# A change to a kernel

A Trainium2 kernel in raw Bass. Each change is traced through the code before it is run; then its result is given, and at the end why.

## The inputs

From the reference program:

~~~python
kernel_name = 'mk_seq_postln_d2_jaxref_r8_812db2'
~~~

The reference program's inputs, by name, type and shape:

~~~text
L0_attn_x: float32 [4, 512, 512]
L0_attn_wq: float32 [512, 4096]
L0_attn_wk: float32 [512, 1024]
L0_attn_wv: float32 [512, 1024]
L0_attn_wo: float32 [4096, 512]
L0_ffn_w12: float32 [1024, 512]
L0_ffn_b12: float32 [1024]
L0_ffn_w3: float32 [512, 512]
L0_ffn_b3: float32 [512]
L1_attn_w_attn: float32 [512, 1536]
L1_attn_b_attn: float32 [1536]
L1_attn_w_proj: float32 [512, 512]
L1_attn_b_proj: float32 [512]
L1_ffn_w12: float32 [1024, 512]
L1_ffn_b12: float32 [1024]
L1_ffn_w3: float32 [512, 512]
L1_ffn_b3: float32 [512]
~~~

## The kernel

This version passes the check below. Parts that the changes do not touch are left out, as marked.

~~~python
import numpy as np
import concourse.bass as bass
from concourse import mybir
from contextlib import ExitStack
P = 128
BATCH, SEQ, HID = 4, 512, 512
U = 2
HALVES = BATCH // U
TT = SEQ // P
HC = HID // P
GROUPS, QH, HD = 8, 4, 128
L0_SCALE = float(HD) ** -0.5
STEPS = GROUPS * U
H1, D1 = 32, 16
CH = HID // P
HPC = P // D1
TRI = TT * (TT + 1) // 2
# ... lines 18 to 21 left out
def build(nc, x, wq, wkv, wo, w12, b12, w3, wc, battn, wproj, bias_rows, rope, mask0, rel, slopes, ident, headmask, out):
# ... lines 23 to 25 left out
    with ctx:
        def sb(name, shape, dt=f32):
            return ctx.enter_context(nc.sbuf_tensor(name, shape, dt))
        def sem(name):
            return ctx.enter_context(nc.semaphore(name))
        stage = sb("stage", [P, 2, 1024])
        w_h = {s: sb(f"w{s}_h", [P, HC * 512], f32r) for s in ("q0", "q1", "o", "kv")}
        w_l = {s: sb(f"w{s}_l", [P, HC * 512], f32r) for s in ("q0", "q1", "o", "kv")}
        xn = sb("xn", [P, U, TT, HID])
        xT_h = sb("xT_h", [P, U, HC, SEQ], f32r)
        xT_l = sb("xT_l", [P, U, HC, SEQ], f32r)
# ... lines 37 to 40 left out
        v_hl = sb("v_hl", [P, 2, 2, TT, P], f32r)
# ... lines 42 to 53 left out
        work = sb("work", [P, 5, 512])
# ... lines 55 to 58 left out
        ident_t = sb("ident_t", [P, P])
# ... lines 60 to 68 left out
        stats = sb("stats", [P, TT, 6])
        meanvar = sb("meanvar", [P, TT, 2])
        newton = sb("newton", [P, 4, TT])
        bank = [ctx.enter_context(nc.psum_tensor(f"bank{i}", [P, 512], f32)) for i in range(8)]
        A, S, T, O = bank[0:2], bank[2:4], bank[4:6], bank[6:8]
# ... lines 74 to 83 left out
        s_x = [sem(f"x_loaded{u}") for u in range(U)]
        s_store = [sem(f"out_stored{u}") for u in range(U)]
        s_bias = sem("bias_row_loaded")
        s_bias_used = sem("bias_row_used")
        s_biased = sem("residual_biased")
        s_ln = sem("layernorm_done")
        s_tr_done = sem("transposed_x")
        s_tr = [sem(f"xT_bank_full{i}") for i in range(2)]
        s_tr_h = sem("xT_high_done")
        s_xT = sem("xT_ready")
        s_tr_free = [sem(f"xT_bank_free{i}") for i in range(2)]
# ... lines 95 to 101 left out
        s_o_free = [sem(f"out_bank_free{i}") for i in range(2)]
# ... lines 103 to 125 left out
        s_d_free = [sem(f"ffn_down_bank_free{i}") for i in range(2)]
# ... lines 127 to 138 left out
        s1_exp = sem("l1_exp_done")
        s1_t = [sem(f"l1_transpose_bank_full{i}") for i in range(2)]
        s1_pT_h = sem("l1_pT_high_done")
        s1_pT = sem("l1_pT_ready")
# ... lines 143 to 148 stand in the diff
        s1_pr = sem("l1_proj_full")
        s1_pr_free = sem("l1_proj_used")
        c_dve = sem("vector_chain")
        N_CONST = 9
        s_seen = {e: sem(f"wait_passed_{e}") for e in ("dve", "pool", "pe")}
        def free(eng, s, uses):
            eng.wait_ge(s, uses + 1)
# ... lines 156 to 160 left out
        def _(sp):
            def load_x(hf, u):
                if hf > 0:
                    sp.wait_ge(s_store[u], 16 * hf)
                sp.dma_start(xn[:, u, :, :], x[hf * U + u]).then_inc(s_x[u], 16)
            def store(hf, u):
                sp.wait_ge(s_ln, hf * 8 + 7 + u)
                sp.dma_start(out[hf * U + u], xn[:, u, :, :]).then_inc(s_store[u], 16)
            def load(m, src, cols):
                for i in range(2):
                    free(sp, s_stage_free[i], m)
                    sp.dma_start(stage[:, i, 0:cols // 2], src[:, i * (cols // 2):(i + 1) * (cols // 2)]) \
                        .then_inc(s_stage[i], 16)
            def load_bias(k, row):
                free(sp, s_bias_used, k)
                sp.dma_start(bias_t[:, :], bias_rows[row]).then_inc(s_bias, 16)
            for s in (*s_stage_free, s_bias_used):
                sp.sem_inc(s, 1)
            sp.dma_start(ident_t[:, :], ident).then_inc(s_ident, 16)
# ... lines 180 to 186 left out
            for hf in range(HALVES):
# ... lines 188 to 217 left out
                for k in range(6):
                    load(m + 7 + k, wc[(2 + k) % CH], 1536)
# ... lines 220 to 222 left out
            for u in range(U):
                store(HALVES - 1, u)
            for u in range(U):
                sp.wait_ge(s_store[u], 16 * HALVES)
        @block.gpsimd
        def _(pool):
            def split(m, slot, fill, cols, also=()):
                free(pool, s_w_free[slot], fill)
                for name, val in also:
                    free(pool, s_w_free[name], val)
                key = {"kv0": "kv", "kv1": "kv", "m": "kv"}.get(slot, slot)
                off = 1024 if slot == "kv1" else 0
                for i in range(2):
# ... lines 236 to 238 left out
                    pool.sem_inc(s_seen["pool"], 1)
                    nc.gpsimd.tensor_copy(w_h[key][:, part], src).then_inc(s_split, 1)
                    pool.wait_ge(s_split, 2 * m + i + 1)
                    low = nc.gpsimd.tensor_tensor(w_l[key][:, part], src, word(w_h[key][:, part]), ALU.subtract)
                    low.then_inc(s_stage_free[i], 1)
# ... lines 244 to 259 stand in the diff
                f = {s: hf * FILLS[s] for s in FILLS}
                with pool.Fori(0, GROUPS // 2) as g2:
                    m = hf * SLABS + g2 * 6
                    for p in range(2):
# ... lines 264 to 269 left out
                split(m + 2, "o", f["o"] + 8, 2048)
                split(m + 3, "m", f["m"], 1536, also=[("kv0", f["kv0"] + 4), ("kv1", f["kv1"] + 4)])
                add_bias(hf, 0, 1)
# ... lines 273 to 280 stand in the diff
                add_bias(hf, 2, 3)
        def three(out_ap, ah, al, bh, bl, first=True, last=True, skip=False):
            nc.tensor.matmul(out_ap, ah, bh, start=first, stop=False, skip_group_check=skip)
            nc.tensor.matmul(out_ap, ah, bl, start=False, stop=False, skip_group_check=skip)
            return nc.tensor.matmul(out_ap, al, bh, start=False, stop=last, skip_group_check=skip)
        def project(out_ap, key, width, col, u, off=0):
            for c in range(HC):
                a = off + c * width + col
                last = three(out_ap, w_h[key][:, a:a + P], w_l[key][:, a:a + P],
                             xT_h[:, u, c, :], xT_l[:, u, c, :], c == 0, c == HC - 1)
            return last
        def down(out_ap, key, t):
            for c in range(4):
                last = three(out_ap, aT_h[:, c, t * P:(t + 1) * P], aT_l[:, c, t * P:(t + 1) * P],
                             w_h[key][:, c * 512:(c + 1) * 512], w_l[key][:, c * 512:(c + 1) * 512],
                             c == 0, c == 3)
            return last
        Q_BANK = ((1, 0), (1, 1), (0, 2), (1, 2))
# ... lines 299 to 303 left out
        def rows_use(c):
            return 5 * c + 8 if c + 1 < CH else 5 * CH - 1
        @block.tensor
        def _(pe):
            pe.wait_ge(s_ident, 16)
            def transpose_x(hf, st, u):
                if st == 0:
                    pe.wait_ge(s_x[u], hf * 16 + 16)
                else:
                    pe.wait_ge(s_ln, hf * 8 + (st - 1) * 2 + u + 1)
                for c in range(HC):
                    free(pe, s_tr_free[c % 2], (hf * 8 + st * 2 + u) * 2 + c // 2)
                    for t in range(TT):
                        last = nc.tensor.transpose(T[c % 2][:, t * P:(t + 1) * P], xn[:, u, t, c * P:(c + 1) * P],
                                                   ident_t[:, :])
# ... lines 319 to 324 stand in the diff
                def k():
                    pe.wait_ge(s_w[f"kv{p}"], hf * FILLS["kv0"] + g + 1)
                    free(pe, s_a_free[0], 3 * n)
                    project(A[0][:, :], "kv", 256, 0, u, off=1024 * p).then_inc(s_a[0], 1)
                def v():
                    free(pe, s_a_free[0], 3 * n + 1)
                    project(A[0][:, :], "kv", 256, P, u, off=1024 * p).then_inc(s_a[0], 1)
                def kv_used():
                    if u == 1:
                        pe.wait_ge(s_a[0], 3 * n + 2)
                        pe.sem_inc(s_w_free[f"kv{p}"], 1)
                def q(h):
                    if h == 0:
                        pe.wait_ge(s_w[f"q{p}"], hf * FILLS[f"q{p}"] + g + 1)
                    b, use = Q_BANK[h]
                    free(pe, s_a_free[b], 3 * n + use)
                    project(A[b][:, :], f"q{p}", 512, h * P, u).then_inc(s_a[b], 1)
                def q_used():
                    if u == 1:
                        pe.wait_ge(s_a[1], 3 * n + 3)
                        pe.sem_inc(s_w_free[f"q{p}"], 1)
                def scores(n, h, u):
# ... lines 347 to 349 left out
                    for i in range(TT):
                        if i % 2 == 0:
                            free(pe, s_s_free[i // 2], 4 * n + h)
                        lo = P if i == 0 else 0
                        k0 = (i - 1) * P + lo
                        last = three(S[i // 2][:, (i % 2) * 256 + lo:(i % 2) * 256 + 256],
                                     q_h[:, h % 2, i * P:(i + 1) * P], q_l[:, h % 2, i * P:(i + 1) * P],
                                     k_h[:, u, k0:(i + 1) * P], k_l[:, u, k0:(i + 1) * P])
                        if i % 2 == 1:
                            last.then_inc(s_s[i // 2], 1)
                def transposes(n, h):
                    pe.wait_ge(s_p, 4 * n + h + 1)
                    for b in range(2):
                        free(pe, s_t_free[b], (5 * n + h + (h > 0)) if b == 0 else (4 * n + h))
                        for k, (i, j) in enumerate(T_BLOCKS[b]):
                            c0 = (j - i + 1) * P
                            last = nc.tensor.transpose(T[b][:, k * P:(k + 1) * P],
                                                       probs[:, h % 2, i, c0:c0 + P], ident_t[:, :])
                        last.then_inc(s_t[b], 1)
                def v_transposes():
                    pe.wait_ge(s_vT, n + 1)
                    free(pe, s_t_free[0], 5 * n + 1)
                    for t in range(TT):
                        last = nc.tensor.transpose(T[0][:, t * P:(t + 1) * P], work[:, 4, t * P:(t + 1) * P],
                                                   ident_t[:, :])
                    last.then_inc(s_t[0], 1)
                def pv(n, h, u):
# ... lines 377 to 380 left out
                    free(pe, s_o_free[b], 4 * n + h // 2)
                    for j in range(TT):
                        w = 2 * P if j < 3 else P
                        seg = slice(j * 2 * P, j * 2 * P + w)
                        last = three(O[b][:, j * P:j * P + w], v_hl[:, u, 0, j, :], v_hl[:, u, 1, j, :],
                                     pT_h[:, h % 2, seg], pT_l[:, h % 2, seg], j == 0, j == 3, skip=True)
                    last.then_inc(s_o[b], 1)
                def wo_tile(n, t):
# ... lines 389 to 392 left out
                    free(pe, s_o_free[b], 4 * n + 2 + t // 2)
                    down(O[b][:, :], "o", t).then_inc(s_o[b], 1)
                def wo_used(n):
                    if ub == 1:
                        pe.wait_ge(s_o[1], 4 * n + 4)
                        pe.sem_inc(s_w_free["o"], 1)
                if front:
                    k()
                if back:
                    pv(n1, 1, ub)
                if front:
                    q(0)
                if back:
                    transposes(n1, 3)
                    pv(n1, 2, ub)
                if front:
                    v()
                    q(1)
                if back:
                    pv(n1, 3, ub)
                if front:
# ... lines 414 to 416 left out
                if back:
                    wo_tile(n1, 0)
                if front:
# ... lines 420 to 423 left out
                if back:
                    wo_tile(n1, 1)
                if front:
                    scores(n, 2, u)
                    v_transposes()
                    q(3)
                    transposes(n, 1)
                if back:
                    wo_tile(n1, 2)
                if front:
                    q_used()
                if back:
                    wo_tile(n1, 3)
                if front:
# ... lines 438 to 440 left out
                if back:
                    wo_used(n1)
            def ffn_up(hf, layer, u, ms):
                f = hf * 4 + layer * 2 + u
                pe.wait_ge(s_xT, (hf * 8 + (2 * layer + 1) * 2 + u) * 4 + 4)
                if layer == 1:
                    free(pe, s1_pr_free, hf * 8 + 8)
                for m in ms:
# ... lines 449 to 452 left out
                    free(pe, s_h_free[m % 2], 2 * f + m // 2)
# ... lines 454 to 456 left out
                    if m % 2 == 1 and u == 1:
                        pe.wait_ge(s_h[1], 2 * f + m // 2 + 1)
                        pe.sem_inc(s_w_free[key], 1)
            def ffn_down(hf, layer, u):
# ... lines 461 to 463 left out
                for t in range(TT):
                    free(pe, s_d_free[t % 2], 2 * f + t // 2)
                    down(O[t % 2][:, :], "o", t).then_inc(s_d[t % 2], 1)
                if u == 1:
                    pe.wait_ge(s_d[1], 2 * f + 2)
                    pe.sem_inc(s_w_free["o"], 1)
            def l1_batch(a0, hf, u):
                def project_chunk(c, col, width=384):
                    return project(O[c % 2][:, :], "q0" if c % 2 else "kv", width, col * P, u)
                def k(c):
                    slot = ("m", "q0")[c % 2]
                    pe.wait_ge(s_w[slot], hf * FILLS[slot] + u * 2 + (1, 6)[c % 2] + c // 2)
                    free(pe, s1_nat, a0 + max(c - 1, 0))
                    project_chunk(c, 1).then_inc(s1_prep, 1)
                def q(c):
                    pe.wait_ge(s1_raw, 3 * (a0 + c) + 1)
                    project_chunk(c, 0).then_inc(s1_prep, 1)
                def v(c):
                    pe.wait_ge(s1_raw, 3 * (a0 + c) + 2)
                    project_chunk(c, 2).then_inc(s1_prep, 1)
                def v_transposes(c):
                    pe.wait_ge(s1_raw, 3 * (a0 + c) + 3)
                    pe.sem_inc(s_w_free[("m", "q0")[c % 2]], 1)
                    for t in range(TT):
                        last = nc.tensor.transpose(O[c % 2][:, t * P:(t + 1) * P], work[:, 4, t * P:(t + 1) * P],
                                                   ident_t[:, :])
                    last.then_inc(s1_prep, 1)
                def reciprocal_rows(c):
                    b = O[(c + 1) % 2]
                    pe.wait_ge(s1_recip, a0 + c + 1)
# ... lines 494 to 500 stand in the diff
                def scores(H, i):
                    c, k = divmod(H, HPC)
                    par, r = divmod(k, 4)
                    if i == Q_ORDER[0] and k == 0:
                        pe.wait_ge(s1_k, a0 + c + 1)
                    if i == Q_ORDER[0] and r == 0:
                        pe.wait_ge(s1_q, 2 * (a0 + c) + par + 1)
                    if i == Q_ORDER[0] and H > 0:
                        pe.wait_ge(s1_exp, 4 * (a0 * HPC + H - 1) + 1)
# ... lines 510 to 514 left out
                def transposes(H, j):
                    Hg = a0 * HPC + H
# ... lines 517 to 520 left out
                    for i in range(j, TT):
                        p0 = (i * (i + 1) // 2 + j) * P
                        last = nc.tensor.transpose(T[j % 2][:, (i - j) * P:(i - j + 1) * P],
                                                   probs1[:, H % 2, p0:p0 + P], ident_t[:, :])
                    last.then_inc(s1_t[j % 2], 1)
                def pv(H, j):
                    c, k = divmod(H, HPC)
                    Hg = a0 * HPC + H
                    if j == 0:
                        pe.wait_ge(s1_vone, Hg + 2)
                        if k == 0:
                            free(pe, s1_rows, a0 + c)
# ... lines 533 to 535 left out
                    last = three(O[c % 2][:, j * P:512], vo[0][:, j, :], vo[1][:, j, :],
                                 pT1_h[:, off:off + w], pT1_l[:, off:off + w], k == 0 and j == 0,
                                 k == HPC - 1 and j == TT - 1, skip=True)
                    if j == TT - 1:
                        last.then_inc(s1_pv, 1)
# ... lines 541 to 543 left out
                v_transposes(0)
                free(pe, s1_pr_free, a0)
                for i in Q_ORDER:
                    scores(0, i)
                for H in range(H1):
                    c, k8 = divmod(H, HPC)
# ... lines 550 to 553 left out
                    if k8 == 0 and c:
# ... lines 555 to 557 left out
                    if H > 0:
                        pv(H - 1, 3)
                    transposes(H, 1)
                    if ahead:
# ... lines 562 to 569 stand in the diff
                            transposes(H, 3)
                        if H == H1 - 1 and j == 1:
                            reciprocal_rows(c)
                pv(H1 - 1, 3)
            for s in (*s_tr_free, *s_a_free, *s_s_free, *s_t_free, *s_o_free, *s_h_free, *s_d_free, s1_nat, s1_rows,
                      s1_pr_free, s1_pv, s1_pv):
                pe.sem_inc(s, 1)
            with pe.Fori(0, HALVES) as hf:
                n0 = hf * STEPS
                transpose_x(hf, 0, 0)
                pe.wait_ge(s_xT, hf * 32 + 4)
                def other_batch():
                    transpose_x(hf, 0, 1)
                    pe.wait_ge(s_xT, hf * 32 + 8)
# ... lines 584 to 586 left out
                l0_step(n0 + 3, hf, 0, 1, 1, True, True)
                with pe.Fori(1, GROUPS // 2) as g2:
                    for s in range(4):
                        l0_step(n0 + g2 * 4 + s, hf, g2, s // 2, s % 2, True, True)
# ... lines 591 to 597 stand in the diff
                    ffn_up(hf, layer, 1, (0, 1))
                    ffn_down(hf, layer, 0)
                    ffn_up(hf, layer, 1, (2, 3))
                    if layer == 0:
# ... lines 602 to 611 stand in the diff
                    for t in range(TT):
                        down(bank[t][:, :], "o", t).then_inc(s1_pr, 1)
                pe.wait_ge(s1_pr, hf * 8 + 8)
                pe.sem_inc(s_w_free["o"], 1)
                ffn(1)
        @block.scalar
        def _(act):
            def copy(dst, src):
                return nc.scalar.activation(dst, src, ACT.Copy)
            def transpose_x(hf, st, u):
                for c in range(HC):
                    act.wait_ge(s_tr[c % 2], (hf * 8 + st * 2 + u) * 2 + c // 2 + 1)
                    copy(xT_h[:, u, c, :], T[c % 2][:, :]).then_inc(s_tr_h, 1)
            def l0_step(n, u, front, back, between=None):
                n1 = n - 1 if back else None
                ub = 1 - u
                def swap(item):
                    b, use = (0, 0) if item == 0 else Q_BANK[item - 1]
                    sbuf = item % 2
                    sidx = (3 * n + item // 2) if sbuf == 0 else (2 * n + item // 2)
                    act.wait_ge(s_a[b], 3 * n + use + 1)
                    free(act, s_swap_free[sbuf], sidx)
                    copy(work[0:64, sbuf, :], A[b][64:128, :])
                    copy(work[64:128, sbuf, :], A[b][0:64, :]).then_inc(s_swap[sbuf], 1)
                def high(item):
                    dst = k_h[:, u, :] if item == 0 else q_h[:, (item - 1) % 2, :]
                    act.wait_ge(s_rot, 5 * n + item + 1)
                    copy(dst, work[:, 2 + item % 2, :]).then_inc(s_rot_h, 1)
                def v_copy():
                    act.wait_ge(s_a[0], 3 * n + 2)
                    copy(work[:, 4, :], A[0][:, :]).then_inc(s_vT, 1)
                    act.wait_ge(s_vT, n + 1)
                    act.sem_inc(s_a_free[0], 1)
                def exps(n, h):
                    for i in range(TT):
# ... lines 647 to 652 left out
                def pT_high(n, h):
                    for b in range(2):
                        act.wait_ge(s_t[b], (5 * n + 1 + h + (h > 0)) if b == 0 else (4 * n + h + 1))
                        w = len(T_BLOCKS[b]) * P
                        copy(pT_h[:, h % 2, b * 512:b * 512 + w], T[b][:, 0:w]).then_inc(s_pT_h, 1)
                def v_high():
                    act.wait_ge(s_t[0], 5 * n + 2)
                    copy(v_hl[:, u, 0, :, :], T[0][:, :].rearrange("p (t d) -> p t d", d=P)).then_inc(s_v_h, 1)
                def aT_high(n, h):
                    act.wait_ge(s_o[h % 2], 4 * n + h // 2 + 1)
                    copy(aT_h[:, h, :], O[h % 2][:, :]).then_inc(s_aT_h, 1)
                if front:
                    swap(0)
                    high(0)
                if back:
                    aT_high(n1, 1)
                if front:
                    swap(1)
                    high(1)
                if back:
                    pT_high(n1, 3)
                    aT_high(n1, 2)
                if front:
                    v_copy()
                    swap(2)
                if back:
                    aT_high(n1, 3)
                if front:
# ... lines 681 to 696 left out
            def ffn_tanh(hf, layer, u, m):
                f = hf * 4 + layer * 2 + u
                act.wait_ge(s_h[m % 2], 2 * f + m // 2 + 1)
                if m >= 2:
                    act.wait_ge(s_g, 4 * f + m - 1)
                nc.scalar.activation(work[:, m % 2, :], (A, S)[m % 2][0][:, :], ACT.Tanh, scale=0.5,
                                     bias=hb12_t[:, layer, m:m + 1]).then_inc(s_tanh, 1)
# ... lines 704 to 710 stand in the diff
                        act.wait_ge(s1_aT, a0 + max(c - 1, 0) + 1)
                    nc.scalar.activation(work[:, buf, :], O[c % 2][:, :], ACT.Identity,
                                         bias=battn_t[:, col * CH + c:col * CH + c + 1]).then_inc(s1_raw, 1)
                    act.wait_ge(s1_raw, 3 * (a0 + c) + k + 1)
                def k_prep(c):
                    raw(c, 0, 1, 3)
                    copy(k_h[:, c % 2, :], work[:, 3, :]).then_inc(s1_kh, 1)
                def q_prep(c):
                    raw(c, 1, 0, 2)
                def q_high(c, e):
                    nc.scalar.activation(q_h[:, e, :], work[:, 2, :], ACT.Copy,
# ... lines 722 to 724 left out
                def v_high(c):
                    act.wait_ge(s1_prep, 5 * a0 + prep_use(c) + 4)
                    act.wait_ge(s1_vone, HPC * (a0 + c) + 1)
                    copy(v_hl[:, 0, 0, :, :], O[c % 2][:, :].rearrange("p (t d) -> p t d", d=P)).then_inc(s1_vh, 1)
                def rows_copy(c):
                    act.wait_ge(s1_prep, 5 * a0 + rows_use(c) + 1)
                    if c == CH - 1:
                        act.wait_ge(s1_aT, a0 + c + 1)
                    copy(work[:, 4, :], O[(c + 1) % 2][:, :]).then_inc(s1_rows, 1)
                def aT_high(c):
                    act.wait_ge(s1_nat, a0 + c + 2)
                    copy(aT_h[:, c, :], work[:, 4, :]).then_inc(s1_aT_h, 1)
                def table(H):
# ... lines 738 to 740 left out
                    nc.scalar.activation(work[:, H % 2, :], rel_t[:, :], ACT.Copy,
                                         scale=slopes_t[:, h:h + 1]).then_inc(s1_tab, 1)
                def exp(H, i):
# ... lines 744 to 747 left out
                    act.wait_ge(s1_masked, 4 * (a0 * HPC + H) + Q_ORDER.index(i) + 1)
# ... lines 749 to 752 left out
                def pT_high(H, j):
                    off, w = PT_UNIT[j]
                    act.wait_ge(s1_t[j % 2], 2 * (a0 * HPC + H) + j // 2 + 1)
                    copy(pT1_h[:, off:off + w], T[j % 2][:, 0:w]).then_inc(s1_pT_h, 1)
# ... lines 757 to 766 left out
                for H in range(H1):
                    c, k8 = divmod(H, HPC)
                    ahead = H + 1 < H1
                    pT_high(H, 0)
                    if k8 == 0 and c:
# ... lines 772 to 776 left out
                        exp(H + 1, Q_ORDER[1])
                    pT_high(H, 2)
                    if ahead:
                        exp(H + 1, Q_ORDER[2])
# ... lines 781 to 786 stand in the diff
                        if k8 == 3:
                            q_prep(c + 1)
                            q_high(c + 1, 0)
                        if k8 == 4:
                            v_prep(c + 1)
                        if k8 == 6:
# ... lines 793 to 796 left out
                    if c + 1 < CH and k8 == 6:
# ... lines 798 to 800 left out
                aT_high(CH - 1)
            for s in s_swap_free:
                act.sem_inc(s, 1)
            with act.Fori(0, HALVES) as hf:
# ... lines 805 to 812 left out
                    for s in range(4):
                        l0_step(n0 + g2 * 4 + s, s % 2, True, True)
                l0_step(n0 + STEPS, 0, False, True)
# ... lines 816 to 822 stand in the diff
                    gated_high(f0, 0)
                    ffn_tanh(hf, layer, 0, 2)
                    gated_high(f0, 1)
# ... lines 826 to 833 left out
                    ffn_tanh(hf, layer, 1, 2)
                    ffn_tanh(hf, layer, 1, 3)
                    gated_high(f1, 2)
# ... lines 837 to 845 stand in the diff
            count = [0]
            def link(ins):
                count[0] += 1
# ... lines 849 to 854 left out
            def low(dst, src, high):
                return nc.vector.tensor_tensor(dst, src, word(high), ALU.subtract)
            def transpose_x(hf, st, u):
                for c in range(HC):
                    dve.wait_ge(s_tr_h, (hf * 8 + st * 2 + u) * 4 + c + 1)
                    low(xT_l[:, u, c, :], T[c % 2][:, :], xT_h[:, u, c, :]).then_inc(s_xT, 1)
                    dve.wait_ge(s_xT, (hf * 8 + st * 2 + u) * 4 + c + 1)
                    dve.sem_inc(s_tr_free[c % 2], 1)
            def l0_step(n, u, front, back, between=None):
                n1 = n - 1 if back else None
                ub = 1 - u
                def rotate(item):
# ... lines 867 to 869 left out
                    rot = work[:, 2 + item % 2, :]
                    dve.wait_ge(s_swap[sbuf], sidx + 1)
                    nc.vector.tensor_tensor(rot, A[b][:, :], cos_t[:, :], ALU.mult).then_inc(s_a_free[b], 1)
                    link(nc.vector.tensor_tensor(work[:, sbuf, :], work[:, sbuf, :], sin_t[:, :], ALU.mult))
                    nc.vector.tensor_tensor(rot, rot, work[:, sbuf, :], ALU.add).then_inc(s_rot, 1)
                    dve.wait_ge(s_rot, 5 * n + item + 1)
                    dve.sem_inc(s_swap_free[sbuf], 1)
                def rot_low(item):
                    dve.wait_ge(s_rot_h, 5 * n + item + 1)
                    rot = work[:, 2 + item % 2, :]
                    if item == 0:
                        low(k_l[:, u, :], rot, k_h[:, u, :]).then_inc(s_k, 1)
                    else:
                        q = (item - 1) % 2
                        low(q_l[:, q, :], rot, q_h[:, q, :]).then_inc(s_q, 1)
                def mask(n, h):
                    for i in range(TT):
                        lo = P if i == 0 else 0
                        col = (h % 2) * 4 + i
                        if i % 2 == 0:
                            dve.wait_ge(s_s[i // 2], 4 * n + h + 1)
                            dve.sem_inc(s_seen["dve"], 1)
# ... lines 892 to 895 left out
                        if i % 2 == 1:
                            dve.wait_ge(s_masked, 16 * n + 4 * h + i + 1)
                            dve.sem_inc(s_s_free[i // 2], 1)
                def normalise(n, h):
                    c0 = (h % 2) * 4
                    dve.wait_ge(s_exp, 16 * n + 4 * h + 4)
                    link(nc.vector.reciprocal(recips[:, c0:c0 + 4], sums[:, 0, c0:c0 + 4]))
                    for i in range(TT):
                        lo = P if i == 0 else 0
                        p = probs[:, h % 2, i, lo:256]
                        last = nc.vector.tensor_scalar(p, p, recips[:, c0 + i:c0 + i + 1], None, ALU.mult)
                    last.then_inc(s_p, 1)
                def pT_low(n, h):
                    for b in range(2):
# ... lines 910 to 912 left out
                        last = low(pT_l[:, h % 2, seg], T[b][:, 0:w], pT_h[:, h % 2, seg])
                        last.then_inc(s_t_free[b], 1)
                    free(dve, s_t_free[1], 4 * n + h + 1)
                    dve.sem_inc(s_pT, 1)
                def v_low():
                    dve.wait_ge(s_v_h, n + 1)
                    low(v_hl[:, u, 1, :, :], T[0][:, :].rearrange("p (t d) -> p t d", d=P),
                        v_hl[:, u, 0, :, :]).then_inc(s_v, 1)
                    dve.wait_ge(s_v, n + 1)
                    dve.sem_inc(s_t_free[0], 1)
                def aT_low(n, h):
                    dve.wait_ge(s_aT_h, 4 * n + h + 1)
                    low(aT_l[:, h, :], O[h % 2][:, :], aT_h[:, h, :]).then_inc(s_aT, 1)
                    dve.wait_ge(s_aT, 4 * n + h + 1)
                    dve.sem_inc(s_o_free[h % 2], 1)
                def accumulate(n, u, t):
                    dve.wait_ge(s_o[t % 2], 4 * n + 3 + t // 2)
                    nc.vector.tensor_tensor(xn[:, u, t, :], O[t % 2][:, :], xn[:, u, t, :], ALU.add)\
                        .then_inc(s_o_free[t % 2], 1)
                restart()
                if front:
                    rotate(0)
# ... lines 935 to 953 stand in the diff
                    normalise(n, 0)
                    rotate(3)
                    mask(n, 1)
# ... lines 957 to 960 left out
                if back:
                    accumulate(n1, ub, 0)
                if front:
                    normalise(n, 1)
                    v_low()
                if back:
                    accumulate(n1, ub, 1)
                if front:
                    mask(n, 2)
                    rotate(4)
                if back:
                    accumulate(n1, ub, 2)
                if front:
                    rot_low(4)
                    normalise(n, 2)
                    pT_low(n, 1)
                if back:
# ... lines 978 to 990 stand in the diff
                var, y, y2, z = (newton[:, k, :] for k in range(4))
                link(nc.vector.tensor_scalar(var, meanvar[:, :, 1], EPS, None, ALU.add))
                link(nc.vector.tensor_scalar(y.bitcast(i32), var.bitcast(i32), 1, None, ALU.logical_shift_right))
                link(nc.vector.tensor_scalar(y.bitcast(i32), y.bitcast(i32), -1.0, RSQRT_MAGIC, ALU.mult, ALU.add))
                for _ in range(3):
# ... lines 996 to 1005 stand in the diff
                e = work[:, m % 2, :]
                g = work[:, 2 + m % 2, :]
                dve.wait_ge(s_tanh, 4 * f + m + 1)
# ... lines 1009 to 1011 left out
                                               ALU.add, ALU.mult).then_inc(s_g, 1)
                dve.wait_ge(s_g, 4 * f + m + 1)
                dve.sem_inc(s_h_free[m % 2], 1)
# ... lines 1015 to 1035 stand in the diff
                def q_low(c, e):
                    dve.wait_ge(s1_qh, 2 * (a0 + c) + e + 1)
                    nc.vector.scalar_tensor_tensor(q_l[:, e, :], work[:, 2, :], headmask_t[:, e:e + 1],
                                                   word(q_h[:, e, :]), ALU.mult, ALU.subtract).then_inc(s1_q, 1)
                def v_low(c):
                    dve.wait_ge(s1_vh, a0 + c + 1)
                    low(v_hl[:, 0, 1, :, :], O[c % 2][:, :].rearrange("p (t d) -> p t d", d=P),
# ... lines 1043 to 1047 left out
                def v_head(H):
                    c, k = divmod(H, HPC)
                    vo = v_one[H % 2]
                    dve.wait_ge(s1_pv, a0 * HPC + H + 1)
                    for part in range(2):
                        nc.vector.tensor_copy(head_columns(vo[part], H - 2), zeros[:, 0:TT * D1].rearrange("p (t e) -> p t e", e=D1))
                    if k == 0:
                        dve.wait_ge(s1_v, a0 + c + 1)
                    for part in range(2):
                        last = nc.vector.tensor_copy(head_columns(vo[part], H), word(head_columns(v_hl[:, 0, part, :, :], H)))
                    last.then_inc(s1_vone, 1)
                def mask(H, i):
                    Hg = a0 * HPC + H
# ... lines 1061 to 1065 left out
                    dve.sem_inc(s_seen["dve"], 1)
                    nc.vector.tensor_tensor_reduce(
                        out=probs1[:, H % 2, p0:p0 + w], in0=bank[i][:, 0:w], in1=work[:, H % 2, 512 - w:512],
                        scale=-1.0, scalar=BIG, op0=ALU.add, op1=ALU.min,
                        accum_out=negmax[:, nm:nm + 1]).then_inc(s1_masked, 1)
                def pT_low(H, j):
                    off, w = PT_UNIT[j]
                    dve.wait_ge(s1_pT_h, 4 * (a0 * HPC + H) + j + 1)
                    low(pT1_l[:, off:off + w], T[j % 2][:, 0:w], pT1_h[:, off:off + w]).then_inc(s1_pT, 1)
                def reciprocals(c):
                    dve.wait_ge(s1_exp, 4 * HPC * (a0 + c + 1))
                    link(nc.vector.reciprocal(recips[:, :], sums[:, c % 2, :]))
                    nc.vector.tensor_copy(work[:, 3, :].rearrange("p (s e) -> p s e", e=D1),
                                          recips[:, :].unsqueeze(2).to_broadcast([P, 32, D1])).then_inc(s1_recip, 1)
                def normalise(c):
                    dve.wait_ge(s1_pv, HPC * (a0 + c + 1) + 2)
                    dve.wait_ge(s1_rows, a0 + c + 2)
                    nc.vector.tensor_tensor(work[:, 4, :], O[c % 2][:, :], work[:, 4, :], ALU.mult).then_inc(s1_nat, 1)
                def aT_low(c):
                    dve.wait_ge(s1_aT_h, a0 + c + 1)
                    low(aT_l[:, c, :], work[:, 4, :], aT_h[:, c, :]).then_inc(s1_aT, 1)
# ... lines 1087 to 1093 left out
                for H in range(H1):
                    c, k8 = divmod(H, HPC)
# ... lines 1096 to 1104 left out
                    if k8 == 7 and c + 1 < CH:
# ... lines 1106 to 1109 left out
                    if ahead:
                        mask(H + 1, Q_ORDER[3])
                        if k8 == 7:
                            reciprocals(c)
                        v_head(H + 1)
                    if k8 == 0 and c:
                        normalise(c - 1)
                    if k8 == 1 and c:
                        aT_low(c - 1)
                    if c + 1 < CH:
                        if k8 == 2:
                            k_low(c + 1)
                        if k8 == 3:
# ... lines 1123 to 1128 stand in the diff
            def l1_residual(hf, u):
                dve.wait_ge(s_biased, hf * 24 + 8 + u * 4 + 4)
                for t in range(TT):
# ... lines 1132 to 1140 stand in the diff
                dve.sem_inc(s, 1)
            with dve.Fori(0, HALVES) as hf:
                restart()
                n0 = hf * STEPS
# ... lines 1145 to 1151 left out
                with dve.Fori(1, GROUPS // 2) as g2:
                    for s in range(4):
                        l0_step(n0 + g2 * 4 + s, s % 2, True, True)
                    restart()
# ... lines 1156 to 1165 stand in the diff
                    for m in range(1, 4):
                        ffn_gate(hf, layer, 0, m)
                        gated_low(hf, layer, 0, m - 1)
                    gated_low(hf, layer, 0, 3)
                    ffn_gate(hf, layer, 1, 0)
                    ffn_gate(hf, layer, 1, 1)
                    ffn_residual(hf, layer, 0)
# ... lines 1173 to 1175 left out
                    ffn_layernorm(hf, layer, 0)
                    ffn_gate(hf, layer, 1, 2)
                    ffn_gate(hf, layer, 1, 3)
                    gated_low(hf, layer, 1, 2)
                    gated_low(hf, layer, 1, 3)
# ... lines 1181 to 1198 stand in the diff
                restart()
SLABS = 24 + 15
def kernel(**inputs):
    import concourse.bacc as bacc
# ... lines 1203 to 1206 left out
    arrays = {"x": np.ascontiguousarray(g["L0_attn_x"].reshape(BATCH, TT, P, HID).transpose(0, 2, 1, 3))}
# ... lines 1208 to 1218 left out
    arrays["wc"] = np.stack([slab(np.concatenate([wa[:, k * HID + c * P:k * HID + (c + 1) * P] for k in range(3)], 1))
                             for c in range(CH)])
# ... lines 1221 to 1243 left out
    out = nc.dram_tensor("out", (BATCH, P, TT, HID), mybir.dt.float32, kind="ExternalOutput").ap()
# ... lines 1245 to 1247 left out
~~~

## The check

Each version is built for the chip and then run in the instruction-level simulator with its race detector on. The run must end, and the outputs must be finite and agree with the reference within bounds. A version can fail by a data race, a semaphore race, a deadlock, NaN or inf, wrong values, a read of memory that it has not written, or a refusal by the build. The simulator fills memory that was never written with NaN and refuses most reads of bytes that still belong to an earlier tile.

## Change 1, to the kernel above

~~~diff
--- before.py
+++ after.py
@@ -143,6 +143,7 @@
         s1_pv = sem("l1_head_pv_done")
         s1_recip = sem("l1_reciprocals_ready")
         s1_rows = sem("l1_reciprocal_rows_copied")
+        s1_xcols = sem("other_batch_columns_copied")
         s1_nat = sem("l1_out_normalised")
         s1_aT_h = sem("l1_aT_high_done")
         s1_aT = sem("l1_aT_ready")
@@ -244,16 +245,17 @@
                     if i == 1:
                         free(pool, s_stage_free[1], m + 1)
                         pool.sem_inc(s_w[slot], 1)
-            def add_bias(hf, k, stage_no):
+            def add_bias(hf, k, stage_no, us=range(U)):
                 pool.wait_ge(s_bias, hf * 48 + 16 * k + 16)
-                for u in range(U):
+                for u in us:
                     pool.wait_ge(s_tr_done, hf * 8 + stage_no * 2 + u + 1)
                     bc = bias_t[:, :]
                     for t in range(TT):
                         last = nc.gpsimd.tensor_tensor(xn[:, u, t, :], xn[:, u, t, :], bc, ALU.add)
                         last.then_inc(s_biased, 1)
-                pool.wait_ge(s_biased, hf * 24 + k * 8 + 8)
-                pool.sem_inc(s_bias_used, 1)
+                if us[-1] == U - 1:
+                    pool.wait_ge(s_biased, hf * 24 + k * 8 + 8)
+                    pool.sem_inc(s_bias_used, 1)
             for s in s_w_free.values():
                 pool.sem_inc(s, 1)
             with pool.Fori(0, HALVES) as hf:
@@ -273,8 +275,10 @@
                 split(m + 4, "q0", f["q0"] + 5, 1536)
                 split(m + 5, "q1", f["q1"] + 5, 2048)
                 split(m + 6, "o", f["o"] + 9, 2048)
-                add_bias(hf, 1, 2)
+                add_bias(hf, 1, 2, (0,))
                 for k in range(6):
+                    if k == 2:
+                        add_bias(hf, 1, 2, (1,))
                     split(m + 7 + k, ("m", "q0")[k % 2], f["m"] + 1 + k // 2 if k % 2 == 0 else f["q0"] + 6 + k // 2, 1536)
                 split(m + 13, "q0", f["q0"] + 9, 2048)
                 split(m + 14, "o", f["o"] + 10, 2048)
@@ -319,6 +323,20 @@
                     last.then_inc(s_tr[c % 2], 1)
                 pe.wait_ge(s_tr[1], (hf * 8 + st * 2 + u) * 2 + 2)
                 pe.sem_inc(s_tr_done, 1)
+            def transpose_other(hf, u, c):
+                use = hf * 8 + 5 + u
+                pe.wait_ge(s1_xcols, (hf * 2 + u) * HC + c + 1)
+                if c == 0:
+                    free(pe, s1_nat, hf * 8 + u * 4 + CH - 1)
+                else:
+                    pe.wait_ge(s_xT, use * 4 + c)
+                for t in range(TT):
+                    last = nc.tensor.transpose(O[0][:, t * P:(t + 1) * P], work[:, 2 + c % 2, t * P:(t + 1) * P],
+                                               ident_t[:, :])
+                last.then_inc(s_tr[c % 2], 1)
+                if c == HC - 1:
+                    pe.wait_ge(s_tr[1], use * 2 + 2)
+                    pe.sem_inc(s_tr_done, 1)
             def l0_step(n, hf, g, p, u, front, back, between=None):
                 n1 = n - 1 if back else None
                 pb, ub = (p if u == 1 else 1 - p), 1 - u
@@ -494,7 +512,7 @@
                     if c < CH - 1:
                         pe.wait_ge(s1_v, a0 + c + 2)
                     else:
-                        free(pe, s1_nat, a0 + c)
+                        pe.wait_ge(s_xT, (hf * 8 + 6 + u) * 4)
                     for t in range(TT):
                         last = nc.tensor.transpose(b[:, t * P:(t + 1) * P], work[:, 3, t * P:(t + 1) * P], ident_t[:, :])
                     last.then_inc(s1_prep, 1)
@@ -562,8 +580,11 @@
                         scores(H + 1, Q_ORDER[2])
                         scores(H + 1, Q_ORDER[3])
                     transposes(H, 2)
-                    if c + 1 < CH and 2 <= k8 <= 5:
-                        (k, q, v, v_transposes)[k8 - 2](c + 1)
+                    if 2 <= k8 <= 5:
+                        if c + 1 < CH:
+                            (k, q, v, v_transposes)[k8 - 2](c + 1)
+                        else:
+                            transpose_other(hf, u, k8 - 2)
                     for j in range(3):
                         pv(H, j)
                         if j == 0:
@@ -591,7 +612,8 @@
                 l0_step(n0 + STEPS, hf, GROUPS // 2, 0, 0, False, True)
                 def ffn(layer):
                     st = 2 * layer + 1
-                    transpose_x(hf, st, 0)
+                    if layer == 0:
+                        transpose_x(hf, st, 0)
                     ffn_up(hf, layer, 0, (0, 1))
                     transpose_x(hf, st, 1)
                     ffn_up(hf, layer, 0, (2, 3))
@@ -602,10 +624,11 @@
                         transpose_x(hf, 2, 0)
                     ffn_down(hf, layer, 1)
                 ffn(0)
-                transpose_x(hf, 2, 1)
-                pe.wait_ge(s_xT, (hf * 8 + 6) * 4)
+                for s in s_d_free:
+                    free(pe, s, 2 * (hf * 4 + 1) + 2)
                 pe.sem_inc(s_seen["pe"], 1)
                 with pe.Fori(0, U) as u:
+                    pe.wait_ge(s_xT, (hf * 8 + 5 + u) * 4)
                     l1_batch(hf * 8 + u * 4, hf, u)
                     pe.wait_ge(s1_aT, hf * 8 + u * 4 + 5)
                     pe.wait_ge(s_w["o"], hf * FILLS["o"] + 10)
@@ -704,7 +727,7 @@
             def gated_high(f, m):
                 act.wait_ge(s_g, 4 * f + m + 1)
                 copy(aT_h[:, m, :], work[:, 2 + m % 2, :]).then_inc(s_g_h, 1)
-            def l1_batch(a0):
+            def l1_batch(a0, hf, u):
                 def raw(c, k, col, buf):
                     act.wait_ge(s1_prep, 5 * a0 + prep_use(c) + k + 1)
                     if k == 2:
@@ -781,6 +804,9 @@
                         exp(H + 1, Q_ORDER[3])
                     if k8 == 1 and c:
                         aT_high(c - 1)
+                    if c == CH - 1 and 2 <= k8 <= 5:
+                        act.wait_ge(s_tr[k8 % 2], (hf * 8 + 5 + u) * 2 + (k8 - 2) // 2 + 1)
+                        copy(xT_h[:, 1 - u, k8 - 2, :], O[0][:, :]).then_inc(s_tr_h, 1)
                     if c + 1 < CH:
                         if k8 == 2:
                             k_prep(c + 1)
@@ -816,7 +842,8 @@
                 def ffn(layer):
                     st = 2 * layer + 1
                     f0, f1 = (hf * 4 + layer * 2 + u for u in range(U))
-                    transpose_x(hf, st, 0)
+                    if layer == 0:
+                        transpose_x(hf, st, 0)
                     ffn_tanh(hf, layer, 0, 0)
                     ffn_tanh(hf, layer, 0, 1)
                     transpose_x(hf, st, 1)
@@ -837,9 +864,8 @@
                     gated_high(f1, 3)
                 ffn(0)
                 transpose_x(hf, 2, 0)
-                transpose_x(hf, 2, 1)
                 with act.Fori(0, U) as u:
-                    l1_batch(hf * 8 + u * 4)
+                    l1_batch(hf * 8 + u * 4, hf, u)
                 ffn(1)
         @block.vector
         def _(dve):
@@ -935,19 +961,25 @@
                     rot_low(0)
                 if back:
                     aT_low(n1, 1)
+                if not front:
+                    free(dve, s_o_free[1], 4 * n1)
+                    ln_stats(0, (0, 1))
                 if front:
                     rotate(1)
                     rot_low(1)
                 if back:
                     pT_low(n1, 3)
+                    if not front:
+                        ln_stats(0, (2, 3))
                     aT_low(n1, 2)
+                if not front:
+                    ln_rsqrt()
                 if front:
                     rotate(2)
                 if back:
                     aT_low(n1, 3)
                 if not front:
-                    free(dve, s_o_free[1], 4 * n1)
-                    layernorm(0)
+                    ln_apply(0)
                 if front:
                     rot_low(2)
                     mask(n, 0)
@@ -978,13 +1010,14 @@
                     accumulate(n1, ub, 3)
                 if front:
                     mask(n, 3)
+                    normalise(n, 3)
                     aT_low(n, 0)
                     pT_low(n, 2)
-                    normalise(n, 3)
-            def layernorm(u, taken=0):
-                for t in range(taken, TT):
+            def ln_stats(u, tiles):
+                for t in tiles:
                     last = nc.vector.bn_stats(stats[:, t, :], xn[:, u, t, :])
                 link(last)
+            def ln_rsqrt():
                 for t in range(TT):
                     last = nc.vector.bn_aggr(meanvar[:, t, :], stats[:, t, :])
                 link(last)
@@ -996,10 +1029,15 @@
                     link(nc.vector.tensor_tensor(y2, y, y, ALU.mult))
                     link(nc.vector.scalar_tensor_tensor(z, y2, -0.5, var, ALU.mult, ALU.mult))
                     link(nc.vector.scalar_tensor_tensor(y, z, 1.5, y, ALU.add, ALU.mult))
+            def ln_apply(u):
                 for t in range(TT):
                     last = nc.vector.tensor_scalar(xn[:, u, t, :], xn[:, u, t, :], meanvar[:, t, 0:1],
                                                    newton[:, 1, t:t + 1], ALU.subtract, ALU.mult)
                 last.then_inc(s_ln, 1)
+            def layernorm(u, taken=0):
+                ln_stats(u, range(taken, TT))
+                ln_rsqrt()
+                ln_apply(u)
             def ffn_gate(hf, layer, u, m):
                 f = hf * 4 + layer * 2 + u
                 b = (A, S)[m % 2]
@@ -1015,21 +1053,21 @@
             def gated_low(hf, layer, u, m):
                 dve.wait_ge(s_g_h, 4 * (hf * 4 + layer * 2 + u) + m + 1)
                 low(aT_l[:, m, :], work[:, 2 + m % 2, :], aT_h[:, m, :]).then_inc(s_gT, 1)
-            def ffn_residual(hf, layer, u):
+            def ffn_residual(hf, layer, u, take_stats=True):
                 f = hf * 4 + layer * 2 + u
                 dve.wait_ge(s_biased, hf * 24 + layer * 16 + u * 4 + 4)
                 for t in range(TT):
                     dve.wait_ge(s_d[t % 2], 2 * f + t // 2 + 1)
                     nc.vector.tensor_tensor(xn[:, u, t, :], O[t % 2][:, :], xn[:, u, t, :], ALU.add)\
                         .then_inc(s_d_free[t % 2], 1)
-                    if t > 0:
+                    if t > 0 and take_stats:
                         free(dve, s_d_free[(t - 1) % 2], 2 * f + (t - 1) // 2 + 1)
                         nc.vector.bn_stats(stats[:, t - 1, :], xn[:, u, t - 1, :])
             def ffn_layernorm(hf, layer, u):
                 f = hf * 4 + layer * 2 + u
                 free(dve, s_d_free[1], 2 * f + 2)
                 layernorm(u, TT - 1)
-            def l1_batch(a0):
+            def l1_batch(a0, hf, u):
                 def k_low(c):
                     dve.wait_ge(s1_kh, a0 + c + 1)
                     low(k_l[:, c % 2, :], work[:, 3, :], k_h[:, c % 2, :]).then_inc(s1_k, 1)
@@ -1123,6 +1161,27 @@
                             q_low(c + 1, 0)
                         if k8 == 6:
                             q_low(c + 1, 1)
+                    if c == 0:
+                        if k8 == 2:
+                            free(dve, s1_pr_free, hf * 8 + u * 4)
+                            dve.sem_inc(s_seen["dve"], 1)
+                            ln_stats(1 - u, range(TT))
+                        if k8 == 3:
+                            ln_rsqrt()
+                        if k8 == 4:
+                            ln_apply(1 - u)
+                    if c == CH - 1 and 1 <= k8 <= 4:
+                        if k8 == 1:
+                            dve.wait_ge(s_ln, hf * 8 + 4 + u)
+                            dve.sem_inc(s_seen["dve"], 1)
+                        nc.vector.tensor_copy(work[:, 2 + (k8 - 1) % 2, :].rearrange("p (t k) -> p t k", k=P),
+                                              xn[:, 1 - u, :, (k8 - 1) * P:k8 * P]).then_inc(s1_xcols, 1)
+                    if c == CH - 1 and 2 <= k8 <= 5:
+                        use = (hf * 8 + 5 + u) * 4 + k8 - 2
+                        dve.wait_ge(s_tr_h, use + 1)
+                        low(xT_l[:, 1 - u, k8 - 2, :], O[0][:, :], xT_h[:, 1 - u, k8 - 2, :]).then_inc(s_xT, 1)
+                        dve.wait_ge(s_xT, use + 1)
+                        dve.sem_inc(s_tr_free[k8 % 2], 1)
                     pT_low(H, 3)
                 normalise(CH - 1)
                 aT_low(CH - 1)
@@ -1132,9 +1191,6 @@
                     dve.wait_ge(s1_pr, hf * 8 + u * 4 + t + 1)
                     nc.vector.tensor_tensor(xn[:, u, t, :], bank[t][:, :], xn[:, u, t, :], ALU.add)\
                         .then_inc(s1_pr_free, 1)
-                free(dve, s1_pr_free, hf * 8 + u * 4 + 4)
-                dve.sem_inc(s_seen["dve"], 1)
-                layernorm(u)
             nc.vector.memset(zeros[:, :], 0.0).then_inc(s_zero, 1)
             dve.wait_ge(s_zero, 1)
             for s in (s1_vone, s1_aT):
@@ -1156,10 +1212,12 @@
                 l0_step(n0 + STEPS, 0, False, True)
                 def ffn(layer):
                     st = 2 * layer + 1
-                    transpose_x(hf, st, 0)
                     if layer == 0:
+                        transpose_x(hf, st, 0)
                         free(dve, s_o_free[1], 4 * (n0 + STEPS))
-                        layernorm(1)
+                    else:
+                        free(dve, s1_pr_free, hf * 8 + 8)
+                    layernorm(1)
                     restart()
                     ffn_gate(hf, layer, 0, 0)
                     transpose_x(hf, st, 1)
@@ -1181,18 +1239,18 @@
                     restart()
                     if layer == 0:
                         transpose_x(hf, 2, 0)
-                    ffn_residual(hf, layer, 1)
-                    ffn_layernorm(hf, layer, 1)
-                    if layer == 0:
-                        transpose_x(hf, 2, 1)
+                    ffn_residual(hf, layer, 1, layer == 1)
+                    if layer == 1:
+                        ffn_layernorm(hf, layer, 1)
                 ffn(0)
+                free(dve, s_d_free[1], 2 * (hf * 4 + 1) + 2)
                 restart()
                 for vo in v_one:
                     for part in vo:
                         for t in range(TT):
                             nc.vector.tensor_copy(part[:, t, :], zeros[:, :])
                 with dve.Fori(0, U) as u:
-                    l1_batch(hf * 8 + u * 4)
+                    l1_batch(hf * 8 + u * 4, hf, u)
                     l1_residual(hf, u)
                     restart()
                 ffn(1)
~~~

### Trace

1. The hunks in order.
- Semaphore `s1_xcols` is added.
- Pool: `add_bias` takes `us`. Bias 1 is split, with batch 1 added at `k == 2` of the split loop.
- PE: `transpose_other` is added. It uses `work[:, 2 + c % 2]`, `O[0]`, `s_tr` and `s_tr_done`.
- PE: the last `reciprocal_rows` waits on `s_xT` instead of `s1_nat`. `transpose_other` is called at c=3, k8 2..5.
- PE: `transpose_x(hf, 3, 0)` and `transpose_x(hf, 2, 1)` go. Waits on `s_d_free` and `s_xT` come in.
- ACT: copies `O[0]` to `xT_h[:, 1 - u]` at c=3. The matching transposes go.
- DVE: `layernorm` is split in three and interleaved in the last `l0_step`. `normalise(n, 3)` moves up.
- DVE: layernorm of batch 1-u is placed at c=0 of `l1_batch`. Column copies and lows are placed at c=3. `ffn_residual` may skip its stats, and the layernorm leaves `l1_residual`.

2. `s_ln` values. Layernorms per half in DVE order are: l0 batch 0 (1), l0 batch 1 (2), ffn0 batch 0 (3), in `l1_batch` u=0 batch 1 (4), in u=1 batch 0 (5), `layernorm(1)` in ffn(1) (6), then 7 and 8. The copy waits for `hf * 8 + 4 + u`, which is 4 or 5, exactly the one just applied. `transpose_x(hf, 3, 1)` waits for hf*8 + 6. `store` waits for 7 and 8. All agree.

3. `s_xT` and `s_tr` values. `use = hf * 8 + 5 + u` is 5 for stage 2 batch 1 and 6 for stage 3 batch 0. Before batch u, PE waits for (5+u)*4, which is 20 (use 4 done) and then 24 (use 5 done). `ffn_up(hf,1,0)` waits for 6*4+4 = 28, which is use 6 done. ACT waits for `s_tr[k8 % 2]` at use*2 + (k8-2)//2 + 1. Columns 0,1,2,3 raise `s_tr[0],[1],[0],[1]`, so the values match. DVE raises `s_tr_free` twice per bank per use, so the later count 7*2 + 1 for `transpose_x(hf,3,1)` is still reached.

4. Can the new transposes overwrite `O[0]` while it is live? At c=3 the heads accumulate in `O[1]`. `O[0]` was the c=2 accumulator, last read by `normalise(2)`. The added `free(pe, s1_nat, hf * 8 + u * 4 + CH - 1)` waits for a0+4. One seed increment plus normalisations 0..2 make a0+4. Columns 1..3 wait for `s_xT` at use*4 + c, which follows both the ACT read and the DVE read of the column before. `reciprocal_rows(3)` writes `O[0]` after s_xT = (6+u)*4, when column 3 has been read. ACT and DVE do not collide in the bank either, since DVE waits for `s_tr_h`.

5. Can the column copies overwrite live `work[:, 2]` or `work[:, 3]`? `work[:, 2]` held the q of chunk 3. ACT reads it in `q_high`, and DVE has waited for `s1_qh` in `q_low(3, 1)` at H=22. The first copy is at H=25. `work[:, 3]` held the broadcast reciprocals of c=2, read by PE in `reciprocal_rows(2)`. `normalise(2)` at H=24 waits for `s1_rows`, which ACT raises after waiting for PE's `s1_prep`. The `work[:, 3]` copy is at H=26. For reuse, column 2 goes to `work[:, 2]` at k8=3, after DVE waited at k8=2 for `s_tr_h` of column 0. Column 3 at k8=4 follows the same wait for column 1. The call site of `reciprocals(3)` is left out. PE's last `reciprocal_rows` comes in H=31, and DVE has consumed column 3 at k8=5 (H=29).

6. Is there a cycle at H=26..29? At H=26 PE needs the copy from the end of DVE H=25, and DVE gets there without anything from PE H=26's new block. At the end of H=26 DVE copies column 1, then waits for ACT's copy of column 0. ACT reaches it after `exp(27, Q_ORDER[3])`. That exp needs the mask DVE issued earlier, and the mask needs scores PE issued before `transposes(H, 2)`. PE's `transposes(26, 2)` needs T[0] free, given by `pT_low(26, 0)`, which is earlier on DVE. `v_head(27)` needs `s1_pv` for head 25, raised by `pv(25, 3)` before the new block. At H=27 PE waits for column 1's copy and s_xT use*4+1, both from DVE H=26. At H=29 the waits are for copy 4 and s_xT use*4+3, both from DVE H=28. No cycle.

7. Pool. `add_bias(hf, 1, 2, (1,))` waits for `s_tr_done` 6, raised at H=29 of batch 0. Which slabs come before it? k=0 and k=1 are chunks 2 and 3 (`wc[(2 + k) % CH]`), all that batch 0 still needs. k=2 onward belong to batch 1. On SP, a load of the third bias row before those loads would stall for `s_bias_used`. Its position is in left-out lines, so it stays open; lines 220 to 222, after the six loads, have room for it. `s_biased` runs 8, 12, 16, and `l1_residual` waits for 12 and then 16.

8. xn hazards. For u=0, `xn[:, 1]` was last written by `ffn_residual(hf, 0, 1, False)`. `free(dve, s_d_free[1], 2 * (hf * 4 + 1) + 2)` waits for the tile 3 write. Tile 2 signals `s_d_free[0]`, which is not awaited here. The Trainium skill says VectorE's queue is strict FIFO and an instruction is held back until the pipe before it empties, but that this alone is no visibility fence. The wait for tile 3's later completion closes tile 2. For u=1, `free(dve, s1_pr_free, hf * 8 + 4)` is seed plus four residual tiles. Pool touches `xn[:, 1]` for stage 2 only after `s_tr_done` 6, hence after the copies. It touches `xn[:, 0]` for stage 3 only after 7.

9. xT writes. In a batch ACT and DVE write `xT[:, 1 - u]`, and PE projects from `xT[:, u]`. The old readers of side 1-u precede, in PE order, the transpose whose `s_tr` ACT waits for. This closes.

10. Removed waits. PE used to start l1 after batch 1's transposes, which covered the O banks. The new loop waits for both `s_d_free` at 2f+3 with f = hf*4+1: seed plus 2(f+1), all of that ffn's tiles. T is covered by s_xT 20. In ffn(1), `ffn_up` keeps `free(pe, s1_pr_free, hf * 8 + 8)`, so banks 0 and 2 have been read. DVE's `layernorm(1)` waits for the same value before its stats.

11. Last `l0_step`. `free(dve, s_o_free[1], 4 * n1)` moves up. At four increments a step, 4*n1+1 covers everything before n1, including the t=3 accumulate of n1-1, the last write of `xn[:, 0]`. Step n1 has ub=1 and accumulates into `xn[:, 1]`. Stats are chained by `link` before `ln_rsqrt`.

12. `normalise(n, 3)` before `aT_low(n, 0)` and `pT_low(n, 2)`: could `s_exp` depend on those two? `exps(n, 3)` needs `mask(n, 3)`, already issued. If ACT does `pT_high(n, 2)` first, that needs T[0] at 5n+4. Seed, `pT_low` 0, `v_low` and `pT_low` 1 supply it. `aT_high(n, 0)` needs only PE's pv of head 0. ACT's order is left out, but neither order closes a cycle through the printed waits.

13. Operands. The column copy is SBUF to SBUF fp32, 128 partitions, 4 by 128 on both sides. The new low has one PSUM input. The new indices `1 - u` use a loop register; `u` is already used as an index in `project` and `l1_residual`. The subtraction is new for a register, and its range is 0..1. The Trainium skill does not say how it is lowered.

14. Weighing. All counts agree and each reused buffer has a closing wait. The riskiest access is the transposes into `O[0]` at c=3, closed by `free(pe, s1_nat, hf * 8 + u * 4 + CH - 1)` and the `s_xT` waits. Residual doubt lies in the unseen bias load position and the `1 - u` index. The forecast is a pass.

Verdict before the run: it passes the check (chance of passing: 83 in 100).

### Result

The version passed the check.

## Why change 1 passed

A near version failed with a data race:

~~~text
PsumBankConflict: PSUM bank conflict (core 0): PE WRITE(bank6) and the earlier DVE READ(bank6) both use PSUM bank 6, partitions 0-31, and nothing orders them: the earlier instruction is DVE instruction #1557 and engine PE is only synchronized with DVE instructions through #1556.
Prior Instruction I-12481 : DVE TensorTensor wait:S[ffn_down_bank_full0]>=R[DVE_tmp_12478] out=[dt.float32@xn_set+3072:[[4096, 128], [1, 512]]] in=[dt.float32@bank6_set:[[512, 128], [1, 512]], dt.float32@xn_set+3072:[[4096, 128], [1, 512]]] op=AluOpType.add  update:S[ffn_down_bank_free0]++1
[cut]
~~~

From that version to this one:

~~~diff
--- before.py
+++ after.py
@@ -625,4 +625,7 @@
                     ffn_down(hf, layer, 1)
                 ffn(0)
+                for s in s_d_free:
+                    free(pe, s, 2 * (hf * 4 + 1) + 2)
+                pe.sem_inc(s_seen["pe"], 1)
                 with pe.Fori(0, U) as u:
                     pe.wait_ge(s_xT, (hf * 8 + 5 + u) * 4)
~~~

The change could most easily have broken at the start of layer 1, on bank 6, which is `O[0]`. Before it, PE ran `transpose_x(hf, 2, 1)` and then waited for `s_xT`. That transpose waited for `s_ln`, which DVE raised only after `ffn_residual(hf, 0, 1)` had read both O banks. The change removes that chain. The remaining wait, `pe.wait_ge(s_xT, (hf * 8 + 5 + u) * 4)`, is 20 in the first half. DVE reaches 20 in `transpose_x(hf, 2, 0)`, before that residual.

The near version lacks only the loop `free(pe, s, 2 * (hf * 4 + 1) + 2)` and the `s_seen["pe"]` increment. Its message names DVE #1557, the add that reads bank6 into `xn_set+3072`: batch 1, tile 2. PE was synchronized only through #1556, likely tile 1's add, which `ffn_down` awaits before tile 3. The PE instruction is cut; it is likely the first `project_chunk` into `O[0]`, since `free(pe, s1_nat, ...)` is met by its seed.

The loop waits for 2f+3 with f = hf*4+1: 5 in the first half, one seed plus two adds for each of f=0 and f=1. The message gives the rule: PE's write and DVE's read of one bank and quadrant must be ordered. The Trainium skill's PSUM page says such a collision is an error on the chip.

The trace in hindsight. The forecast was right. Step 10 decided it: it saw that the removed transposes had covered the O banks and closed that with the two `s_d_free` waits at 2f+3, which recounts correctly. Step 14 ranked the c=3 transposes into `O[0]` as riskiest; the near run failed earlier, at the entry to layer 1. Step 7 left the third bias load's position open, step 12 left ACT's order open, and steps 5 and 6 leaned on unprinted call sites and waits. The pass settles for the simulator that the bias load causes no deadlock and that the `1 - u` register index builds. Step 8's closing of tile 2 through tile 3's completion is an inference; its behaviour on a chip was not run.

To carry over. When a transpose or layernorm handoff is moved out from between two phases, list every PSUM bank its wait chain also protected, and check that the next phase's first write to each bank waits for the last reader, since a seeded semaphore of the new phase may already be met.
